# A change to a kernel

A Trainium2 kernel in raw Bass. Each change is traced through the code before it is run; then its result is given, and at the end why.

## The inputs

The reference program's inputs, by name, type and shape:

~~~text
x: float32 [50000, 128]
src: int32 [25000]
dst: int32 [25000]
edge_type_9: int32 [25000]
edge_weight1: float32 [25000, 1]
L0_gnn_W: float32 [128, 256]
L1_gnn_bn0_gamma: float32 [128]
L1_gnn_bn0_beta: float32 [128]
L1_gnn_W1: float32 [128, 128]
L1_gnn_b1: float32 [128]
L1_gnn_bn1_gamma: float32 [128]
L1_gnn_bn1_beta: float32 [128]
L1_gnn_W2: float32 [128, 128]
L1_gnn_b2: float32 [128]
L1_gnn_bn2_gamma: float32 [128]
L1_gnn_bn2_beta: float32 [128]
L2_gnn_W: float32 [128, 128]
L2_gnn_b: float32 [128]
L3_gnn_W_msg: float32 [128, 128]
L3_gnn_b_msg: float32 [128]
L3_gnn_edge_embed: float32 [9, 128]
L3_gnn_W_ih: float32 [384, 128]
L3_gnn_W_hh: float32 [384, 128]
L3_gnn_b_ih: float32 [384]
L3_gnn_b_hh: float32 [384]
~~~

## The kernel

This version passes the check below. Parts that the changes do not touch are left out, as marked.

~~~python
import numpy as np
import concourse.bass as bass
from concourse import mybir
N_NODES, N_EDGES, F = 50000, 25000, 128
P = 128
STEPS = 49
NT = 8
ET = 4
NODE_TILES, EDGE_TILES = STEPS * NT, STEPS * ET
NPAD, EPAD = NODE_TILES * P, EDGE_TILES * P
W1C = F + 4
NTYPES = 9
# ... lines 13 to 19 stand in the diff
class Stage:
    def __init__(self, nc, name, per):
        self.sem = nc.alloc_semaphore(name)
        self.per = per
    def before(self, phase):
        return sum(STEPS * self.per.get(p, 0) for p in PHASES[:PHASES.index(phase)])
    def at(self, phase, step, k=None):
        per = self.per[phase]
        return step * per + (self.before(phase) + (per if k is None else k))
    def end(self, phase):
        return self.before(phase) + STEPS * self.per.get(phase, 0)
class Slots:
    def __init__(self, nc, name, per, n):
        own = [nc.alloc_semaphore(f"{name}{s}") for s in range(n)]
        self.sems = own * (4 // n)
# ... lines 35 to 37 left out
    def at(self, phase, q, s, back=0):
        q, s = q + (s - back) // 4 if (s - back) // 4 else q, (s - back) % 4
        per = 16 * self.per[phase]
        return q * (per * (4 // self.n)) + (self.before(phase, s) + per * (s // self.n + 1))
    def end(self, phase, s):
        return self.before(phase, s) + 16 * self.per.get(phase, 0) * len(range(s % self.n, STEPS, self.n))
def steps(eng, *stages):
    longest = max(lag for lag, _ in stages)
    first = (4 + longest + 3) // 4
    def turn(t):
        for lag, body in stages:
            if 0 <= t - lag < STEPS:
                body(t - lag, (t - lag) // 4, (t - lag) % 4)
    for t in range(4 * first):
        turn(t)
    with eng.Fori(first, STEPS // 4) as group:
        for i in range(4):
            for lag, body in stages:
                back = (i - lag) // 4
                body(group * 4 + (i - lag), group + back if back else group, (i - lag) % 4)
    for t in range(STEPS - 1, STEPS + longest):
        turn(t)
def early(step, n):
    return isinstance(step, int) and step < n
def build(nc, x, gidx_d, dst_d, nxt_d, typ_d, wgt_d, dstrow_d, WaT, WbT, W1, W2, WL2T, WmT, WihT, WhhT,
# ... lines 63 to 66 left out
    add, sub, mul, mx, eq = ALU.add, ALU.subtract, ALU.mult, ALU.max, ALU.is_equal
    def sb(name, shape, dt=f32):
        return nc.alloc_sbuf_tensor(name, shape, dt)
# ... lines 70 to 80 left out
    iota_lo, iota_hi = sb("iota_lo", [P, P]), sb("iota_hi", [P, NODE_TILES])
# ... lines 82 to 84 left out
    emb_sb, bmsg_sb = sb("emb_sb", [NTYPES, F]), sb("bmsg_sb", [NTYPES, F])
# ... lines 86 to 93 left out
    hi_f, lo_f = sb("hi_f", [P, EDGE_TILES]), sb("lo_f", [P, EDGE_TILES])
# ... lines 95 to 97 left out
    drow = [sb(f"drow{s}", [P, 1 + ET * P], i32) for s in range(4)]
# ... lines 99 to 108 left out
    def four(name, shape, n, dt=f32):
        return [sb(f"{name}{s}", shape, dt) for s in range(n)] * (4 // n)
# ... lines 111 to 114 left out
    nstd, nrs, nbias = sb("nstd", [P, NT]), four("nrs", [P, NT], 2), four("nbias", [P, NT], 2)
    zb = four("z", [P, NT, F], 4)
    zT = four("zT", [P, NT * F], 2)
    yout = four("yout", [P, NT, W1C], 4)
    hbuf = four("hbuf", [P, NT, F + 1], 2)
    aT = four("aT", [P, NT * F], 2)
    rn = [sb(f"rn{g}", [P, 4 * P]) for g in range(2)]
    hmn = [sb(f"hmn{g}", [P, 4 * P]) for g in range(2)]
    upd = four("upd", [P, 2, 4 * P], 2)
    grow, srow = four("grow", [P, ET], 4, u32), four("srow", [P, ET], 2, u32)
    msg = [b[:, 0:ET, :] for b in zb]
    sel = [b[:, ET:2 * ET, :] for b in zb]
    msgw = [b[:, 0:ET, :] for b in yout]
# ... lines 128 to 142 stand in the diff
    tp_ps, y_ps, gram_ps = bank[0:2], bank[2:4], bank[7]
    deg_ps = bank[6]
    zT_ps, aT_ps, back_ps = bank[0], bank[2], [bank[3], bank[1]]
    r_ps, hn_ps, in_ps, u_ps = bank[4:8]
    D = DENSE
    loaded = Slots(nc, "loaded", {p: 1 for p in ["E0"] + D}, 4)
    agg_in = Slots(nc, "agg_in", {p: 1 for p in D}, 4)
    stored = Slots(nc, "stored", {p: 1 for p in D}, 4)
    gathered = Slots(nc, "gathered", {p: ET for p in EDGE}, 4)
    scattered = Slots(nc, "scattered", {p: ET for p in EDGE}, 2)
    drow_in = Slots(nc, "drow_in", {p: 1 for p in EDGE}, 4)
    idx_ok, srow_ok = (Stage(nc, n, {p: 1 for p in EDGE}) for n in ("idx_ok", "srow_ok"))
    cols_ok = Stage(nc, "cols_ok", {p: 3 for p in EDGE})
    estats = Stage(nc, "estats", {p: ET for p in LN_EDGE})
    emoments = Stage(nc, "emoments", {p: ET for p in LN_EDGE})
    ers_ok = Stage(nc, "ers_ok", {p: 1 for p in LN_EDGE})
    eww_ok = Stage(nc, "eww_ok", {p: 1 for p in EDGE})
    centred = Stage(nc, "centred", {p: ET for p in LN_EDGE})
    scaled = Stage(nc, "scaled", {"E1": ET, "E2": 1, "E4": ET})
# ... lines 162 to 177 stand in the diff
               "A3": ((MEAN, mean), (RSTD, rstd), (AGG, sqd), (SELF, dinv2)),
               "A5": ((AGG, sqd), (SELF, dinv2)), "A6": ((RSTD, rstd), (BIAS, mbias)),
               "A7": (), "A8": ((RSTD, rstd), (BIAS, mbias))}
    ncols_ok = Stage(nc, "ncols_ok", {p: len(COLUMNS[p]) for p in D})
    z_ok = Stage(nc, "z_ok", {p: NT for p in ("A1", "A3", "A6", "A8")})
    agg_ok = Stage(nc, "agg_ok", {"A1": NT, "A3": NT, "A5": NT, "A6": 2, "A7": 1})
    tp_done = Stage(nc, "tp_done", {"A1": 2, "A3": 2, "A5": 2, "A8": 4})
    zT_raw = Stage(nc, "zT_raw", {"A3": 2})
    zT_ok = Stage(nc, "zT_ok", {"A1": 2, "A3": 2, "A5": 2, "A8": 4})
    y_done = Stage(nc, "y_done", {"A1": 2, "A3": 2, "A5": 2, "A8": NT})
    y_raw = Stage(nc, "y_raw", {"A3": NT, "A5": NT, "A6": 2})
    y_ok = Stage(nc, "y_ok", {"A1": 2, "A3": 1, "A5": 1, "A6": 1, "A7": 1, "A8": 2})
    gelu_ok = Stage(nc, "gelu_ok", {"A7": 1})
# ... lines 191 to 193 left out
    nstd_ok = Stage(nc, "nstd_ok", {"A1": 1})
    nrs_ok = Stage(nc, "nrs_ok", {"A1": 1})
    nbias_ok = Stage(nc, "nbias_ok", {"A1": 1})
    h_ok = Stage(nc, "h_ok", {"A1": NT})
    gram_done = Stage(nc, "gram_done", {"A1": 1, "A3": 1, "A5": 1})
    gate_ok = Stage(nc, "gate_ok", {"A8": 4})
    hn_ok = Stage(nc, "hn_ok", {"A8": 2})
    nin_ok = Stage(nc, "nin_ok", {"A8": 2})
    tanh_ok = Stage(nc, "tanh_ok", {"A8": 2})
    hmn_ok = Stage(nc, "hmn_ok", {"A8": 2})
    zhn_ok = Stage(nc, "zhn_ok", {"A8": 2})
    nzh_ok = Stage(nc, "nzh_ok", {"A8": 2})
    back_done = Stage(nc, "back_done", {"A8": 2})
# ... lines 207 to 214 stand in the diff
    READY = 1
    W_DMAS, E_DMAS = 8 + 2 + 1 + 3, 6
    MOM_OF = {"E0": 0, "A6": 1, "A7": 2}
    WEIGHT_LAG = {"E0": 3, "E1": 3, "E2": 3, "E3": 4, "E4": 4}
    COEF_OF = {"A1": 0, "A3": 1, "A5": 2}
    SRC = {"E0": x, "E1": x1_d, "E2": t1_d, "E3": x2_d, "E4": x3_d}
    XIN = {"A1": x, "A3": x1_d, "A5": t1_d, "A6": x1_d, "A7": x2_d, "A8": x3_d}
    DIN = {"A1": agg_d, "A3": agg_d, "A5": agg_d, "A6": t2_d, "A7": agg_d, "A8": agg_d}
    OUT = {"A1": x1_d, "A3": t1_d, "A5": t2_d, "A6": x2_d, "A7": x3_d, "A8": out}
    EW = {"E0": wb, "E1": w1, "E2": w2, "E3": wl2}
    NW = {"A1": wa, "A3": w1, "A5": w2}
    def held(eng, semaphore, value):
# ... lines 227 to 233 stand in the diff
        for s in range(landed.n):
            held(eng, landed.sems[s], landed.end(last, s))
        if last in COEF_OF:
            held(eng, coef_ready, COEF_OF[last] + 1)
    with nc.Block() as block:
        @block.sync
        def _(sp):
            for a, b in ((gidx, gidx_d), (dst_i, dst_d), (nxt_i, nxt_d), (typ_i, typ_d), (wgt, wgt_d)):
                sp.dma_start(a[:], b).then_inc(edges_in, 16)
            sp.dma_start(vec[:], vecs).then_inc(edges_in, 16)
            for a, b in ((wa, WaT), (wb, WbT), (w1, W1), (w2, W2), (wl2, WL2T), (wm, WmT), (wih, WihT), (whh, WhhT)):
                sp.dma_start(a[:], b).then_inc(weights_in, 16)
            sp.dma_start(emb_sb[:], emb).then_inc(weights_in, 16)
            sp.dma_start(bmsg_sb[:], rows[3:4, :].to_broadcast([NTYPES, F])).then_inc(weights_in, 16)
            sp.dma_start(gb[:], gate_biases).then_inc(weights_in, 16)
            for i in range(3):
                sp.dma_start(row[:, i, :], rows[i:i + 1, :].to_broadcast([P, F])).then_inc(weights_in, 16)
            def transfers(ph):
# ... lines 252 to 254 left out
                def load(c, q, s):
                    if not early(c, 4):
                        if ph == "E0":
                            held(sp, nstats.sem, nstats.at(ph, c - 4))
                        else:
                            held(sp, y_ok.sem, y_ok.at(ph, c - 4))
                    sp.dma_start(xin[s][:], src[c]).then_inc(loaded.sems[s], 16)
                    if ph != "E0":
# ... lines 263 to 268 stand in the diff
                def store(c, q, s):
                    held(sp, y_ok.sem, y_ok.at(ph, c))
                    width = W1C if ph == "A1" else F
                    sp.dma_start(ov[c], yout[s][:, :, 0:width]).then_inc(stored.sems[s], 16)
                if ph == "E0":
                    steps(sp, (0, destinations), (1, load))
                elif ph in EDGE:
                    steps(sp, (0, destinations))
                elif ph == "A8":
# ... lines 278 to 284 stand in the diff
                sp.wait_ge(stored.sems[s], stored.end("A8", s))
        @block.gpsimd
        def _(pool):
            nc.gpsimd.memset(ident[:], 0.0).then_inc(consts, 1)
            nc.gpsimd.memset(ones[:], 1.0).then_inc(consts, 1)
            nc.gpsimd.iota(iota_lo[:], [[1, P]], base=0, channel_multiplier=0,
                           allow_small_or_imprecise_dtypes=True).then_inc(consts, 1)
            nc.gpsimd.iota(iota_hi[:], [[1, NODE_TILES]], base=0, channel_multiplier=0,
# ... lines 293 to 299 left out
            def edge(ph):
                table = SRC[ph]
                def gather(c, q, s):
                    if not early(c, 4):
                        held(pool, gathered.sems[s], gathered.at(ph, q, s, 4))
                        held(pool, seg_done.sem, seg_done.at(ph, c - 4))
                    nc.gpsimd.tensor_copy(grow[s][:], gidx[:, bass.ds(c * ET, ET)]).then_inc(idx_ok.sem, 1)
                    held(pool, idx_ok.sem, idx_ok.at(ph, c))
                    for k in range(ET):
                        to = msgw[s][:, k, :] if ph == "E1" else msg[s][:, k, :]
                        pool.indirect_dma_start(
                            out=to, out_offset=None, in_=table,
                            in_offset=bass.IndirectOffsetOnAxis(ap=grow[s][:, k:k + 1], axis=0),
                        ).then_inc(gathered.sems[s], 16)
                def scatter(c, q, s):
                    if not early(c, 2):
                        held(pool, scattered.sems[s], scattered.at(ph, q, s, 2))
                    nc.gpsimd.tensor_copy(srow[s][:], scat[:, bass.ds(c * ET, ET)]).then_inc(srow_ok.sem, 1)
                    held(pool, srow_ok.sem, srow_ok.at(ph, c))
                    held(pool, res_ok.sem, res_ok.at(ph, c))
                    for k in range(ET):
                        src = res[s][:, k, :]
                        pool.indirect_dma_start(
                            out=agg_d, out_offset=bass.IndirectOffsetOnAxis(ap=srow[s][:, k:k + 1], axis=0),
# ... lines 324 to 332 stand in the diff
                elif ph == "A6":
                    def body(c, q, s):
                        held(pool, agg_in.sems[s], agg_in.at("A6", q, s))
                        nc.gpsimd.tensor_tensor(din[s][:], din[s][:], a_row[2][:, None, :].to_broadcast([P, NT, F]),
                                                mul).then_inc(agg_ok.sem, 1)
                        held(pool, agg_ok.sem, agg_ok.at("A6", c, 1))
                        nc.gpsimd.tensor_tensor(din[s][:], din[s][:], c_row[2][:, None, :].to_broadcast([P, NT, F]),
                                                add).then_inc(agg_ok.sem, 1)
                    steps(pool, (0, body))
        @block.scalar
        def _(act):
# ... lines 344 to 350 left out
            def edge(ph):
                def std(c, q, s):
                    act.wait_ge(emoments.sem, emoments.at(ph, c))
                    root(estd[:], emv[:, :, 1]).then_inc(estd_ok.sem, 1)
                def middle(c, q, s):
                    if ph == "E3":
                        act.wait_ge(seg_ok.sem, seg_ok.at(ph, c))
                        if not early(c, 2):
                            act.wait_ge(out_done.sem, out_done.at(ph, c - 2))
                        nc.scalar.activation(act_in[s], segT[s], ACT.Gelu_apprx_tanh).then_inc(act_ok.sem, 1)
# ... lines 361 to 380 stand in the diff
                    act.wait_ge(agg_in.sems[s], agg_in.at(ph, q, s))
                    act.wait_ge(ncols_ok.sem, ncols_ok.at(ph, c))
                    for k in range(NT):
                        nc.scalar.mul(din[s][:, k, :], din[s][:, k, :], ncol[s][:, 2, k:k + 1]).then_inc(agg_ok.sem, 1)
                def rows(c, q, s, tiles=range(NT)):
                    act.wait_ge(loaded.sems[s], loaded.at(ph, q, s))
                    act.wait_ge(ncols_ok.sem, ncols_ok.at(ph, c))
                    if not early(c, 4):
                        last = tp_done if ph == "A8" else y_ok
                        act.wait_ge(last.sem, last.at(ph, c - 4))
# ... lines 391 to 393 left out
                def transposed(c, q, s):
                    if not early(c, 2):
                        act.wait_ge(y_done.sem, y_done.at(ph, c - 2))
                    for g in range(2):
                        cols = slice(g * 4 * F, (g + 1) * 4 * F)
# ... lines 399 to 402 left out
                        else:
                            ready_to = zT_raw if ph == "A3" else zT_ok
                            nc.scalar.activation(zT[s][:, cols], tp_ps[g][:], ACT.Relu).then_inc(ready_to.sem, 1)
                    if ph == "A3":
                        for g in range(2):
                            cols = slice(g * 4 * F, (g + 1) * 4 * F)
# ... lines 409 to 416 left out
                def std(c, q, s):
# ... lines 418 to 426 left out
                def gates(c, q, s, g):
# ... lines 428 to 430 left out
                    nc.scalar.activation(rn[g][:], r_ps[:], ACT.Sigmoid, bias=gb[:, 0:1]).then_inc(gate_ok.sem, 1)
# ... lines 432 to 435 left out
                def new(c, q, s, g):
                    act.wait_ge(nin_ok.sem, nin_ok.at(ph, c, g + 1))
                    nc.scalar.activation(rn[g][:], rn[g][:], ACT.Tanh, bias=gb[:, 2:3]).then_inc(tanh_ok.sem, 1)
                def turned(c, q, s, g):
# ... lines 440 to 442 left out
                    cols = slice(g * 4 * P, (g + 1) * 4 * P)
                    act.wait_ge(tp_done.sem, tp_done.at(ph, c, 2 * g + 1))
                    nc.scalar.copy(zT[s][:, cols], zT_ps[:]).then_inc(zT_ok.sem, 1)
                    act.wait_ge(tp_done.sem, tp_done.at(ph, c, 2 * g + 2))
                    nc.scalar.copy(aT[s][:, cols], aT_ps[:]).then_inc(zT_ok.sem, 1)
# ... lines 448 to 451 left out
                if ph == "A1":
                    steps(act, (4, std), (1, scale), (2, transposed), (4, norm))
                elif ph in ("A3", "A5"):
                    steps(act, (1, scale), (2, transposed))
                elif ph == "A6":
                    steps(act, (1, rows))
                elif ph == "A7":
                    steps(act, (1, gelu))
                else:
# ... lines 461 to 467 stand in the diff
                    if ph == "E0":
                        act.wait_ge(degs, 2)
                        nc.scalar.activation(sqd[:], sqd[:], ACT.Sqrt).then_inc(degs, 1)
                else:
# ... lines 472 to 480 left out
        def _(pe):
            pe.wait_ge(consts, 7)
            pe.wait_ge(weights_in, 16 * W_DMAS)
            def edge(ph):
                def message(c, q, s):
                    pe.wait_ge(act_ok.sem, act_ok.at(ph, c))
# ... lines 487 to 493 stand in the diff
                    if ph in ("E1", "E2"):
                        pe.wait_ge(msg_ok.sem, msg_ok.at(ph, c))
                    elif ph == "E4":
                        pe.wait_ge(scaled.sem, scaled.at(ph, c))
                        pe.wait_ge(onehot_ok.sem, onehot_ok.at(ph, c))
                        if not start:
                            pe.wait_ge(act_ok.sem, act_ok.at(ph, c - 1))
                    else:
                        pe.wait_ge(centred.sem, centred.at(ph, c))
                    if not early(c, 2):
                        if ph == "E4":
                            pe.wait_ge(act_ok.sem, act_ok.at(ph, c - 2))
                        else:
                            pe.wait_ge(seg_ok.sem, seg_ok.at(ph, c - 2))
                    if ph == "E4":
                        for k in range(ET):
                            nc.tensor.matmul(cnt_ps[0:NTYPES, k * P:(k + 1) * P], onehot[s][:, k, :], sel[s][:, k, :],
                                             start=True, stop=True)
                    for k in range(ET):
# ... lines 513 to 524 stand in the diff
                    else:
                        pe.wait_ge(seg_ok.sem, seg_ok.at(ph, c))
                    if not early(c, 2):
                        pe.wait_ge(res_ok.sem, res_ok.at(ph, c - 2))
                    src = (act_in if ph == "E3" else segT)[s]
                    for k in range(ET):
                        o, i = out_ps[s][:, k * F:(k + 1) * F], src[:, k * P:(k + 1) * P]
                        last = nc.tensor.transpose(o, i, ident[:]) if ph == "E4" else \
                            nc.tensor.matmul(o, i, EW[ph][:], start=True, stop=True)
                    last.then_inc(out_done.sem, 1)
                if ph == "E4":
                    steps(pe, (3, message), (4, weight), (1, sums))
                else:
                    steps(pe, (WEIGHT_LAG[ph], weight), (1, sums))
            def dense(ph):
                def transposes(c, q, s):
                    for g in range(2):
                        if ph == "A5":
                            pe.wait_ge(loaded.sems[s], loaded.at(ph, q, s))
                        else:
                            pe.wait_ge(z_ok.sem, z_ok.at(ph, c, 4 * g + 4))
                        if not early(c, 1):
                            pe.wait_ge((zT_raw if ph == "A3" else zT_ok).sem,
                                       (zT_raw if ph == "A3" else zT_ok).at(ph, c - 1, g + 1))
                        for k in range(4 * g, 4 * g + 4):
                            src = xin[s] if ph == "A5" else zb[s]
                            last = nc.tensor.transpose(tp_ps[g][:, k % 4 * P:(k % 4 + 1) * P], src[:, k, :], ident[:])
                        last.then_inc(tp_done.sem, 1)
                def products(c, q, s):
                    for g in range(2):
# ... lines 555 to 561 left out
                        for k in range(4 * g, 4 * g + 4):
                            o = y_ps[g][:, k % 4 * F:(k % 4 + 1) * F]
                            nc.tensor.matmul(o, zT[s][:, k * P:(k + 1) * P], NW[ph][:], start=True, stop=False)
                            last = nc.tensor.matmul(o, ident[:], din[s][:, k, :], start=False, stop=True)
                        last.then_inc(y_done.sem, 1)
                def turn(c, q, s, g):
                    for i, (ps, rows) in enumerate(((zT_ps, zb[s]), (aT_ps, din[s]))):
                        if i == 0:
                            pe.wait_ge(z_ok.sem, z_ok.at(ph, c, 4 * g + 4))
                        else:
                            pe.wait_ge(agg_in.sems[s], agg_in.at(ph, q, s))
# ... lines 573 to 576 left out
                        for k in range(4):
                            last = nc.tensor.transpose(ps[:, k * P:(k + 1) * P], rows[:, 4 * g + k, :], ident[:])
                        last.then_inc(tp_done.sem, 1)
                def gate_products(c, q, s, g):
                    pe.wait_ge(zT_ok.sem, zT_ok.at(ph, c, 2 * g + 2))
                    h, a = (b[s][:, g * 4 * P:(g + 1) * 4 * P] for b in (zT, aT))
                    for ps, parts, reader, k in (
# ... lines 584 to 590 left out
                        for j, (w, x_, i) in enumerate(parts):
                            last = nc.tensor.matmul(ps[:], w[:, i * F:(i + 1) * F], x_, start=j == 0,
                                                    stop=j == len(parts) - 1)
                        last.then_inc(y_done.sem, 1)
                def back(c, q, s, g):
# ... lines 596 to 598 left out
                    for k in range(4):
                        last = nc.tensor.transpose(back_ps[g][:, k * F:(k + 1) * F], upd[s][:, g, k * P:(k + 1) * P],
                                                   ident[:])
                    last.then_inc(back_done.sem, 1)
                def half(body, g):
                    return lambda c, q, s: body(c, q, s, g)
                def gram(c, q, s):
                    if ph == "A1":
# ... lines 607 to 609 left out
                    r = hbuf[s] if ph == "A1" else yout[s]
                    for k in range(NT):
                        last = nc.tensor.matmul(gram_ps[:, 0:F + 1], r[:, k, 0:F], r[:, k, 0:F + 1],
                                                start=early(c, 1) and k == 0, stop=False,
                                                skip_group_check=True)
                    last.then_inc(gram_done.sem, 1)
                if ph == "A8":
                    steps(pe, (3, half(gate_products, 0)), (4, half(back, 0)), (4, half(back, 1)), (2, half(turn, 0)),
                          (3, half(gate_products, 1)), (2, half(turn, 1)))
                elif ph == "A1":
# ... lines 620 to 626 stand in the diff
                elif ph in ("A1", "A3", "A5", "A8"):
                    dense(ph)
                if ph in COEF_OF:
                    pe.wait_ge(coef, 9 * COEF_OF[ph] + 9)
                    nc.tensor.matmul(bank[6][:, 0:F], ones[:], diag_a[:], start=True, stop=True)
                    nc.tensor.matmul(bank[6][:, F:2 * F], ones[:], diag_c[:], start=True, stop=True).then_inc(coef_rows, 1)
        @block.vector
        def _(dve):
# ... lines 635 to 662 left out
            def moments(ph, c, rows_of):
# ... lines 664 to 666 left out
                if not early(c, 1):
# ... lines 668 to 670 left out
            def keep(ph, c):
                held(dve, nmoments.sem, nmoments.at(ph, c))
                v.tensor_copy(mean[:, bass.ds(c * NT, NT)], nmv[:, :, 0]).then_inc(kept.sem, 1)
                v.tensor_copy(rstd[:, bass.ds(c * NT, NT)], nmv[:, :, 1]).then_inc(kept.sem, 1)
            def edge(ph):
# ... lines 676 to 689 stand in the diff
                        return
                    raw = msgw[s] if ph == "E1" else msg[s]
                    dve.wait_ge(gathered.sems[s], gathered.at(ph, q, s))
                    for k in range(ET):
                        v.bn_stats(est[:, k, :], raw[:, k, 0:F]).then_inc(estats.sem, 1)
# ... lines 695 to 697 left out
                def front(c, q, s):
                    m = msg[s]
                    raw = msgw[s] if ph == "E1" else m
                    if ph not in LN_EDGE:
                        dve.wait_ge(gathered.sems[s], gathered.at(ph, q, s))
                    else:
                        dve.wait_ge(emoments.sem, emoments.at(ph, c))
                        if ph == "E1" and not early(c, 4):
                            dve.wait_ge(seg_done.sem, seg_done.at(ph, c - 4))
                        for k in range(ET):
                            v.tensor_scalar(m[:, k, :], raw[:, k, 0:F], emv[:, k, 0:1], 0.0, sub, mx)\
                                .then_inc(centred.sem, 1)
                        dve.wait_ge(estd_ok.sem, estd_ok.at(ph, c))
# ... lines 711 to 716 stand in the diff
                        v.tensor_copy(eww[:], raw[:, :, F]).then_inc(eww_ok.sem, 1)
                        v.tensor_copy(dinv_src[:, bass.ds(c * ET, ET)], raw[:, :, F])
                    elif ph == "E2":
                        v.tensor_copy(eww[:], ecol[s][:, 1, :]).then_inc(eww_ok.sem, 1)
                    elif ph == "E3":
                        v.tensor_tensor(eww[:], ers[:], ecol[s][:, 1, :], mul).then_inc(eww_ok.sem, 1)
                    else:
                        v.memset(eww[:], 1.0).then_inc(eww_ok.sem, 1)
                    if ph == "E1":
                        dve.wait_ge(centred.sem, centred.at(ph, c))
                        for k in range(ET):
                            v.scalar_tensor_tensor(m[:, k, :], m[:, k, :], ers[:, k:k + 1], a_row[0][:], mul, mul)\
# ... lines 729 to 732 left out
                    elif ph == "E2":
# ... lines 734 to 736 left out
                        v.tensor_tensor(m, m, c_row[1][:, None, :].to_broadcast([P, ET, F]), add)\
                            .then_inc(msg_ok.sem, 1)
                    elif ph == "E4":
                        dve.wait_ge(centred.sem, centred.at(ph, c))
                        for k in range(ET):
                            v.tensor_scalar(m[:, k, :], m[:, k, :], ers[:, k:k + 1], None, mul).then_inc(scaled.sem, 1)
                        if not early(c, 2):
                            dve.wait_ge(seg_done.sem, seg_done.at(ph, c - 2))
                        for k in range(ET):
                            v.tensor_scalar(onehot[s][:, k, :], iota_lo[:, 0:NTYPES], ecol[s][:, 2, k:k + 1], None, eq)\
                                .then_inc(onehot_ok.sem, 1)
                    dve.wait_ge(eww_ok.sem, eww_ok.at(ph, c))
                    if not early(c, 4):
                        held(dve, seg_done.sem, seg_done.at(ph, c - 4))
# ... lines 751 to 767 stand in the diff
                        dve.wait_ge(msg_done.sem, msg_done.at(ph, c))
                        ps = msg_ps
# ... lines 770 to 776 stand in the diff
                        if k > 0:
                            carry = segT[s][:, k * P - 1:k * P]
                            held(dve, seg_ok.sem, seg_ok.at(ph, c, k))
                        elif start:
                            carry = zero_col[:]
# ... lines 782 to 791 stand in the diff
                        keep(ph, c - 1)
                    dve.wait_ge(loaded.sems[s], loaded.at(ph, q, s))
# ... lines 794 to 800 stand in the diff
                    keep(ph, STEPS - 1)
            def dense(ph):
                def columns(c, q, s):
                    if not early(c, 4):
                        last = z_ok if ph == "A8" else y_ok
                        held(dve, last.sem, last.at(ph, c - 4))
                    for i, a in COLUMNS[ph]:
                        v.tensor_copy(ncol[s][:, i, :], a[:, bass.ds(c * NT, NT)]).then_inc(ncols_ok.sem, 1)
                def front(c, q, s):
                    if ph in ("A1", "A3"):
                        held(dve, ncols_ok.sem, ncols_ok.at(ph, c))
                        dve.wait_ge(loaded.sems[s], loaded.at(ph, q, s))
                        if not early(c, 4):
                            held(dve, tp_done.sem, tp_done.at(ph, c - 4))
                        for k in range(NT):
                            v.tensor_scalar(zb[s][:, k, :], xin[s][:, k, :], ncol[s][:, 0, k:k + 1],
                                            ncol[s][:, 1, k:k + 1], sub, mul).then_inc(z_ok.sem, 1)
                    if ph == "A7":
                        dve.wait_ge(agg_in.sems[s], agg_in.at(ph, q, s))
                        v.tensor_tensor(din[s][:], din[s][:], row[:, 2:3, :].to_broadcast([P, NT, F]), add)\
                            .then_inc(agg_ok.sem, 1)
                def back(c, q, s):
                    X, Dn, Y, z = xin[s], din[s], yout[s], zb[s]
                    if not early(c, 4):
                        held(dve, stored.sems[s], stored.at(ph, q, s, 4))
# ... lines 826 to 829 left out
                    if ph == "A1":
                        v.tensor_copy(Y[:, :, F:W1C], ncol[s][:, 3, :, None].to_broadcast([P, NT, 4]))
                        for g in range(2):
                            ks = slice(4 * g, 4 * g + 4)
                            dve.wait_ge(y_done.sem, y_done.at(ph, c, g + 1))
                            v.scalar_tensor_tensor(Y[:, ks, 0:F], y_ps[g][:].rearrange("p (k f) -> p k f", f=F), 0.0,
                                                   X[:, ks, :], mx, add).then_inc(y_ok.sem, 1)
                    if ph in ("A3", "A5"):
                        for k in range(NT):
                            dve.wait_ge(y_done.sem, y_done.at(ph, c, k // 4 + 1))
                            v.scalar_tensor_tensor(Y[:, k, 0:F], y_ps[k // 4][:, k % 4 * F:(k % 4 + 1) * F],
                                                   ncol[s][:, 3, k:k + 1], row[:, 0 if ph == "A3" else 1, :],
                                                   mul, add).then_inc(y_raw.sem, 1)
# ... lines 843 to 849 left out
                    if ph == "A6":
# ... lines 851 to 854 left out
                        v.tensor_tensor(z[:], z[:], X[:], add).then_inc(y_raw.sem, 1)
                        dve.wait_ge(y_raw.sem, y_raw.at(ph, c, 2))
                        dve.wait_ge(agg_ok.sem, agg_ok.at(ph, c))
                        v.tensor_tensor(Y[:, :, 0:F], z[:], Dn[:], add).then_inc(y_ok.sem, 1)
                    if ph == "A7":
                        dve.wait_ge(gelu_ok.sem, gelu_ok.at(ph, c))
                        v.tensor_tensor(Y[:, :, 0:F], z[:], X[:], add).then_inc(y_ok.sem, 1)
# ... lines 862 to 864 left out
                def candidate(c, q, s, g):
                    dve.wait_ge(gate_ok.sem, gate_ok.at(ph, c, 2 * g + 1))
                    dve.wait_ge(y_done.sem, y_done.at(ph, c, 4 * g + 2))
                    v.scalar_tensor_tensor(rn[g][:], hn_ps[:], gb[:, 5:6], rn[g][:], add, mul).then_inc(hn_ok.sem, 1)
                    dve.wait_ge(hn_ok.sem, hn_ok.at(ph, c, g + 1))
                    dve.wait_ge(y_done.sem, y_done.at(ph, c, 4 * g + 3))
                    v.tensor_tensor(rn[g][:], rn[g][:], in_ps[:], add).then_inc(nin_ok.sem, 1)
                def mix(c, q, s, g):
# ... lines 873 to 877 left out
                    v.tensor_tensor(u, d, u, mul).then_inc(zhn_ok.sem, 1)
                    dve.wait_ge(zhn_ok.sem, zhn_ok.at(ph, c, g + 1))
                    v.tensor_tensor(u, u, n, add).then_inc(nzh_ok.sem, 1)
                def new_rows(c, q, s, g):
                    if not early(c, 4):
                        held(dve, stored.sems[s], stored.at(ph, q, s, 4))
                    ks = slice(4 * g, 4 * g + 4)
                    dve.wait_ge(back_done.sem, back_done.at(ph, c, g + 1))
                    v.tensor_tensor(yout[s][:, ks, 0:F], back_ps[g][:].rearrange("p (k f) -> p k f", f=F),
                                    xin[s][:, ks, :], add).then_inc(y_ok.sem, 1)
                def half(body, g):
                    return lambda c, q, s: body(c, q, s, g)
                def tail(c, q, s):
# ... lines 891 to 902 left out
                    v.tensor_copy(rstd[:, bass.ds(c * NT, NT)], nrs[s][:]).then_inc(kept.sem, 1)
                    v.tensor_copy(mbias[:, bass.ds(c * NT, NT)], nbias[s][:]).then_inc(kept.sem, 1)
                later = 2 if ph in ("A6", "A7") else 3
                stages = [(0, columns), (1, front)]
# ... lines 907 to 909 left out
                if ph == "A8":
                    stages = [(3, half(candidate, 0)), (4, half(mix, 1)), (4, half(new_rows, 0)), (4, half(new_rows, 1)),
                              (3, half(mix, 0)), (3, half(candidate, 1)), (0, columns)]
                steps(dve, *stages)
            def roots(ph):
                i = MOM_OF[ph]
                held(dve, kept.sem, kept.end(ph))
# ... lines 917 to 920 left out
                v.scalar_tensor_tensor(mbias[:], mean[:], -1.0, rstd[:], mul, mul).then_inc(mom, 1)
                dve.wait_ge(mom, 3 * i + 3)
            def coefficients(ph):
# ... lines 924 to 929 left out
                dve.wait_ge(gram_done.sem, gram_done.end(ph))
# ... lines 931 to 937 left out
                one(v.tensor_tensor(a_col[i][:], bn_col[:, 5:6], vec[:, 2 * i:2 * i + 1], mul))
                one(v.scalar_tensor_tensor(c_col[i][:], a_col[i][:], bn_col[:, 0:1], vec[:, 2 * i + 1:2 * i + 2], mul, sub))
                v.tensor_scalar(diag_a[:], ident[:], a_col[i][:], None, mul)
                v.tensor_scalar(diag_c[:], ident[:], c_col[i][:], -1.0, mul, mul).then_inc(coef, 1)
                k[0] += 1
                dve.wait_ge(coef, k[0])
                v.tensor_scalar(c_col[i][:], c_col[i][:], -1.0, None, mul)
                dve.wait_ge(coef_rows, i + 1)
                v.tensor_copy(a_row[i][:], bank[6][:, 0:F]).then_inc(coef_end, 1)
                v.tensor_copy(c_row[i][:], bank[6][:, F:2 * F]).then_inc(coef_end, 1)
                dve.wait_ge(coef_end, 2 * i + 2)
                if i == 2:
# ... lines 950 to 961 stand in the diff
                        dve.wait_ge(degs, 3)
                        v.tensor_scalar(rdeg[:], deg[:], 1.0, None, mx).then_inc(degs, 1)
                        dve.wait_ge(degs, 4)
                        v.reciprocal(rdeg[:], rdeg[:]).then_inc(degs, 1)
                        v.reciprocal(dinv[:], sqd[:]).then_inc(degs, 1)
                        v.tensor_scalar(dinv2[:], deg[:], 1.0, None, add).then_inc(degs, 1)
# ... lines 968 to 971 left out
                else:
                    gate(dve, ph)
                    if ph in ("A3", "A5"):
# ... lines 975 to 980 left out
                    if ph in COEF_OF:
                        if ph == "A1":
                            for s in range(4):
                                held(dve, stored.sems[s], stored.end("A1", s))
                        coefficients(ph)
_OUT = "out_dram"
def kernel(**inputs):
# ... lines 988 to 998 left out
    drow = np.full((1, 1 + EPAD), DST_NONE, dst.dtype)
    drow[0, 0] = DST_NONE + 1
# ... lines 1001 to 1020 left out
    args = [nc.dram_tensor(f"in_{n}", a.shape, mybir.dt.from_np(a.dtype), kind="ExternalInput").ap()
            for n, a in arrays.items()]
    args.append(nc.dram_tensor(_OUT, (NPAD, F), mybir.dt.float32, kind="ExternalOutput").ap())
# ... lines 1024 to 1026 left out
~~~

## The check

Each version is built for the chip and then run in the instruction-level simulator with its race detector on. The run must end, and the outputs must be finite and agree with the reference within bounds. A version can fail by a data race, a semaphore race, a deadlock, NaN or inf, wrong values, a read of memory that it has not written, or a refusal by the build. The simulator fills memory that was never written with NaN and refuses most reads of bytes that still belong to an earlier tile.

## Change 1, to the kernel above

~~~diff
--- before.py
+++ after.py
@@ -13,7 +13,7 @@
 EPS = 1e-5
 DST_NONE = 60000
 LAST_ROWS = N_NODES - (NODE_TILES - 2) * P
-PHASES = ["E0", "A1", "E1", "A3", "E2", "A5", "A6", "E3", "A7", "E4", "A8"]
+PHASES = ["D0", "E0", "A1", "E1", "A3", "E2", "A5", "A6", "E3", "A7", "E4", "A8"]
 EDGE = ["E0", "E1", "E2", "E3", "E4"]
 LN_EDGE = ["E0", "E1", "E3", "E4"]
 DENSE = ["A1", "A3", "A5", "A6", "A7", "A8"]
@@ -128,15 +128,14 @@
     segT = [b[:, 0:ET * P] for b in zT]
     act_in = [b[:, ET * P:2 * ET * P] for b in zT]
     ecol = four("ecol", [P, 3, ET], 4)
-    lastcol = four("lastcol", [P, ET], 4)
     est, emv = sb("est", [P, ET, 6]), sb("emv", [P, ET, 2])
     estd, ers, eww = sb("estd", [P, ET]), sb("ers", [P, ET]), sb("eww", [P, ET])
     onehot = four("onehot", [P, ET, NTYPES], 2)
-    cmask = sb("cmask", [P, P])
-    cnt = sb("cnt", [NTYPES, ET * P])
+    first = [hmn[0], hmn[1], rn[0], rn[1]]
+    cnt = four("cnt", [NTYPES, ET * P], 2)
     res = four("res", [P, ET, F], 2)
-    oh_lo, oh_hi = sb("oh_lo", [P, ET, P], bf16), sb("oh_hi", [P, ET, NODE_TILES], bf16)
-    digit = sb("digit", [P, 2, ET])
+    oh_lo, oh_hi = four("oh_lo", [P, ET, P], 2, bf16), four("oh_hi", [P, ET, NODE_TILES], 2, bf16)
+    high, low = four("high", [P, ET], 2), four("low", [P, ET], 2)
     bank = [nc.alloc_psum_tensor(f"bank{i}", [P, 512], f32) for i in range(8)]
     seg_ps, out_ps = bank[0:2] * 2, bank[2:4] * 2
     cnt_ps, msg_ps = bank[4], bank[5]
@@ -162,16 +161,17 @@
     msg_ok = Stage(nc, "msg_ok", {"E1": 1, "E2": 1})
     sel_ok = Stage(nc, "sel_ok", {p: ET for p in EDGE})
     onehot_ok = Stage(nc, "onehot_ok", {"E4": ET})
-    mask_ok = Stage(nc, "mask_ok", {p: ET for p in EDGE})
+    mask_ok = Stage(nc, "mask_ok", {p: 1 for p in EDGE})
     seg_ok = Stage(nc, "seg_ok", {p: ET for p in EDGE})
     res_ok = Stage(nc, "res_ok", {p: 1 for p in EDGE})
-    oh_ok = Stage(nc, "oh_ok", {"E0": 2 * ET})
+    high_ok, low_ok = Stage(nc, "high_ok", {"D0": 1}), Stage(nc, "low_ok", {"D0": 1})
+    hi_ok, lo_ok = Stage(nc, "hi_ok", {"D0": ET}), Stage(nc, "lo_ok", {"D0": ET})
     estd_ok = Stage(nc, "estd_ok", {p: 1 for p in LN_EDGE})
     act_ok = Stage(nc, "act_ok", {"E3": 1, "E4": 2})
     seg_done = Stage(nc, "seg_done", {p: 1 for p in EDGE})
     msg_done = Stage(nc, "msg_done", {"E4": 1})
     out_done = Stage(nc, "out_done", {p: 1 for p in EDGE})
-    deg_done = Stage(nc, "deg_done", {"E0": 1})
+    deg_done = Stage(nc, "deg_done", {"D0": 1})
     ST = ["E0", "A1", "A6", "A7"]
     MEAN, RSTD, AGG, SELF, BIAS = range(5)
     COLUMNS = {"A1": ((MEAN, mean), (RSTD, rstd), (AGG, rdeg), (SELF, dinv)),
@@ -207,8 +207,6 @@
     mom, mom_std = sem("mom"), sem("mom_std")
     consts, weights_in, edges_in = sem("consts"), sem("weights_in"), sem("edges_in")
     filled, prep, ready, degs = sem("filled"), sem("prep"), sem("ready"), sem("degs")
-    digits_ok = Stage(nc, "digits_ok", {"E0": 2})
-    last_ok = Stage(nc, "last_ok", {p: 1 for p in EDGE})
     coef_end, ones_ok = sem("coef_end"), sem("ones_ok")
     coef, coef_std, coef_rows, coef_ready, passed = (sem("coef"), sem("coef_std"), sem("coef_rows"),
                                                      sem("coef_ready"), sem("passed"))
@@ -227,7 +225,7 @@
         eng.wait_ge(semaphore, value)
         eng.sem_inc(passed, 1)
     def gate(eng, phase):
-        if phase == "E0":
+        if PHASES.index(phase) <= 1:
             return
         last = PHASES[PHASES.index(phase) - 1]
         landed = scattered if last in EDGE else stored
@@ -263,6 +261,7 @@
                         sp.dma_start(din[s][:], other[c]).then_inc(agg_in.sems[s], 16)
                 def destinations(c, q, s):
                     if not early(c, 4):
+                        held(sp, sel_ok.sem, sel_ok.at(ph, c - 4))
                         held(sp, mask_ok.sem, mask_ok.at(ph, c - 4))
                     sp.dma_start(drow[s][:], dstrow_d[0:1, bass.ds(c * (ET * P), 1 + ET * P)].to_broadcast([P, 1 + ET * P]))\
                         .then_inc(drow_in.sems[s], 16)
@@ -278,7 +277,7 @@
                     steps(sp, (0, load), (4, store))
                 else:
                     steps(sp, (0, load), (3, store))
-            for ph in PHASES:
+            for ph in PHASES[1:]:
                 gate(sp, ph)
                 transfers(ph)
             for s in range(4):
@@ -324,9 +323,21 @@
                             in_=src, in_offset=None, bounds_check=NPAD - 1, oob_is_err=False,
                         ).then_inc(scattered.sems[s], 16)
                 steps(pool, (0, gather), (WEIGHT_LAG[ph] + 1, scatter))
+            def low_columns(c, q, s):
+                if not early(c, 2):
+                    held(pool, lo_ok.sem, lo_ok.at("D0", c - 2))
+                nc.gpsimd.tensor_copy(low[s][:], lo_f[:, bass.ds(c * ET, ET)]).then_inc(low_ok.sem, 1)
+            def low_digits(c, q, s):
+                held(pool, low_ok.sem, low_ok.at("D0", c))
+                if not early(c, 2):
+                    held(pool, deg_done.sem, deg_done.at("D0", c - 2))
+                for k in range(ET):
+                    nc.gpsimd.tensor_scalar(oh_lo[s][:, k, :], iota_lo[:], low[s][:, k:k + 1], None, eq)\
+                        .then_inc(lo_ok.sem, 1)
             held(pool, ready, READY)
+            steps(pool, (1, low_digits), (0, low_columns))
             held(pool, filled, 16 * STEPS)
-            for ph in PHASES:
+            for ph in PHASES[1:]:
                 gate(pool, ph)
                 if ph in EDGE:
                     edge(ph)
@@ -361,20 +372,20 @@
                     else:
                         act.wait_ge(seg_done.sem, seg_done.at(ph, c))
                         if not early(c, 2):
-                            act.wait_ge(msg_done.sem, msg_done.at(ph, c - 1))
+                            act.wait_ge(msg_done.sem, msg_done.at(ph, c - 2))
                         nc.scalar.copy(act_in[s], seg_ps[s][:]).then_inc(act_ok.sem, 1)
-                        nc.scalar.copy(cnt[:], cnt_ps[0:NTYPES, :]).then_inc(act_ok.sem, 1)
+                        nc.scalar.copy(cnt[s][:], cnt_ps[0:NTYPES, :]).then_inc(act_ok.sem, 1)
                 def result(c, q, s):
                     if not early(c, 2):
                         act.wait_ge(scattered.sems[s], scattered.at(ph, q, s, 2))
                     act.wait_ge(out_done.sem, out_done.at(ph, c))
                     nc.scalar.copy(res[s][:].rearrange("p k f -> p (k f)"), out_ps[s][:]).then_inc(res_ok.sem, 1)
                 stages = []
-                if ph in LN_EDGE:
-                    stages.append((0, std))
                 if ph in ("E3", "E4"):
                     stages.append((3 if ph == "E3" else 2, middle))
                 stages.append((WEIGHT_LAG[ph], result))
+                if ph in LN_EDGE:
+                    stages.append((0, std))
                 steps(act, *stages)
             def dense(ph):
                 def scale(c, q, s):
@@ -461,7 +472,7 @@
                     steps(act, (3, half(gates, 0)), (1, rows_half(0)), (3, half(new, 0)), (2, half(turned, 0)),
                           (3, half(gates, 1)), (1, rows_half(1)), (3, half(new, 1)), (2, half(turned, 1)))
             act.wait_ge(weights_in, 16 * W_DMAS)
-            for ph in PHASES:
+            for ph in PHASES[1:]:
                 gate(act, ph)
                 if ph in EDGE:
                     edge(ph)
@@ -487,7 +498,7 @@
                     if not early(c, 1):
                         pe.wait_ge(seg_ok.sem, seg_ok.at(ph, c - 1))
                     nc.tensor.matmul(msg_ps[:], wm[:], act_in[s], start=True, stop=False)
-                    nc.tensor.matmul(msg_ps[:], emb_sb[:], cnt[:], start=False, stop=True).then_inc(msg_done.sem, 1)
+                    nc.tensor.matmul(msg_ps[:], emb_sb[:], cnt[s][:], start=False, stop=True).then_inc(msg_done.sem, 1)
                 def sums(c, q, s):
                     start = early(c, 1)
                     pe.wait_ge(sel_ok.sem, sel_ok.at(ph, c))
@@ -513,12 +524,6 @@
                         last = nc.tensor.matmul(seg_ps[s][:, k * P:(k + 1) * P], msg[s][:, k, :], sel[s][:, k, :],
                                                 start=True, stop=True)
                     last.then_inc(seg_done.sem, 1)
-                    if ph == "E0":
-                        pe.wait_ge(oh_ok.sem, oh_ok.at(ph, c))
-                        for k in range(ET):
-                            last = nc.tensor.matmul(deg_ps[:, 0:NODE_TILES], oh_lo[:, k, :], oh_hi[:, k, :],
-                                                    start=start and k == 0, stop=False, skip_group_check=True)
-                        last.then_inc(deg_done.sem, 1)
                 def weight(c, q, s):
                     if ph == "E3":
                         pe.wait_ge(act_ok.sem, act_ok.at(ph, c))
@@ -620,7 +625,15 @@
                     steps(pe, (3, products), (2, transposes), (5, gram))
                 else:
                     steps(pe, (3, products), (2, transposes), (4, gram))
-            for ph in PHASES:
+            def degrees(c, q, s):
+                pe.wait_ge(lo_ok.sem, lo_ok.at("D0", c))
+                pe.wait_ge(hi_ok.sem, hi_ok.at("D0", c))
+                for k in range(ET):
+                    last = nc.tensor.matmul(deg_ps[:, 0:NODE_TILES], oh_lo[s][:, k, :], oh_hi[s][:, k, :],
+                                            start=early(c, 1) and k == 0, stop=False, skip_group_check=True)
+                last.then_inc(deg_done.sem, 1)
+            steps(pe, (0, degrees))
+            for ph in PHASES[1:]:
                 gate(pe, ph)
                 if ph in EDGE:
                     edge(ph)
@@ -676,14 +689,10 @@
                 def columns(c, q, s):
                     if not early(c, 4):
                         held(dve, sel_ok.sem, sel_ok.at(ph, c - 4))
-                        held(dve, mask_ok.sem, mask_ok.at(ph, c - 4))
                     v.tensor_copy(ecol[s][:, 0, :], dst_f[:, bass.ds(c * ET, ET)]).then_inc(cols_ok.sem, 1)
                     v.tensor_copy(ecol[s][:, 1, :], (dinv_src if ph == "E2" else wgt)[:, bass.ds(c * ET, ET)])\
                         .then_inc(cols_ok.sem, 1)
                     v.tensor_copy(ecol[s][:, 2, :], typ_f[:, bass.ds(c * ET, ET)]).then_inc(cols_ok.sem, 1)
-                    held(dve, drow_in.sems[s], drow_in.at(ph, q, s))
-                    v.tensor_copy(lastcol[s][:], drow[s][:, 0:ET * P].rearrange("p (k q) -> p k q", q=P)[:, :, 0])\
-                        .then_inc(last_ok.sem, 1)
                 def statistics(c, q, s):
                     columns(c, q, s)
                     if ph not in LN_EDGE:
@@ -711,6 +720,7 @@
                         v.reciprocal(ers[:], estd[:]).then_inc(ers_ok.sem, 1)
                         dve.wait_ge(ers_ok.sem, ers_ok.at(ph, c))
                     held(dve, cols_ok.sem, cols_ok.at(ph, c))
+                    held(dve, drow_in.sems[s], drow_in.at(ph, q, s))
                     if ph == "E0":
                         v.tensor_copy(eww[:], ers[:]).then_inc(eww_ok.sem, 1)
                     elif ph == "E1":
@@ -751,17 +761,12 @@
                     for k in range(ET):
                         v.tensor_scalar(sel[s][:, k, :], drow[s][:, k * P + 1:k * P + 1 + P],
                                         ecol[s][:, 0, k:k + 1], eww[:, k:k + 1], eq, mul).then_inc(sel_ok.sem, 1)
-                def digits(c, q, s):
-                    if not early(c, 1):
-                        held(dve, deg_done.sem, deg_done.at(ph, c - 1))
-                    v.tensor_copy(digit[:, 0, :], hi_f[:, bass.ds(c * ET, ET)]).then_inc(digits_ok.sem, 1)
-                    v.tensor_copy(digit[:, 1, :], lo_f[:, bass.ds(c * ET, ET)]).then_inc(digits_ok.sem, 1)
-                    held(dve, digits_ok.sem, digits_ok.at(ph, c))
-                    for k in range(ET):
-                        v.tensor_scalar(oh_hi[:, k, :], iota_hi[:], digit[:, 0, k:k + 1], None, eq)\
-                            .then_inc(oh_ok.sem, 1)
-                        v.tensor_scalar(oh_lo[:, k, :], iota_lo[:], digit[:, 1, k:k + 1], None, eq)\
-                            .then_inc(oh_ok.sem, 1)
+                    if not early(c, 4):
+                        held(dve, seg_ok.sem, seg_ok.at(ph, c - 4))
+                    v.tensor_tensor(first[s][:].rearrange("p (k q) -> p k q", q=P),
+                                    drow[s][:, 1:1 + ET * P].rearrange("p (k q) -> p k q", q=P),
+                                    drow[s][:, 0:ET * P].rearrange("p (k q) -> p k q", q=P)[:, :, 0:1]
+                                    .to_broadcast([P, ET, P]), eq).then_inc(mask_ok.sem, 1)
                 def totals(c, q, s):
                     start = early(c, 1)
                     if ph == "E4":
@@ -770,7 +775,7 @@
                     else:
                         dve.wait_ge(seg_done.sem, seg_done.at(ph, c))
                         ps = seg_ps[s]
-                    held(dve, last_ok.sem, last_ok.at(ph, c))
+                    held(dve, mask_ok.sem, mask_ok.at(ph, c))
                     if not early(c, 2):
                         held(dve, out_done.sem, out_done.at(ph, c - 2))
                     for k in range(ET):
@@ -782,10 +787,8 @@
                         else:
                             carry = segT[(s + 3) % 4][:, ET * P - 1:ET * P]
                             held(dve, seg_ok.sem, seg_ok.at(ph, c - 1))
-                        v.tensor_scalar(cmask[:], drow[s][:, k * P + 1:k * P + 1 + P],
-                                        lastcol[s][:, k:k + 1], carry, eq, mul).then_inc(mask_ok.sem, 1)
-                        dve.wait_ge(mask_ok.sem, mask_ok.at(ph, c, k + 1))
-                        v.tensor_tensor(segT[s][:, k * P:(k + 1) * P], ps[:, k * P:(k + 1) * P], cmask[:], add)\
+                        cols = slice(k * P, (k + 1) * P)
+                        v.scalar_tensor_tensor(segT[s][:, cols], first[s][:, cols], carry, ps[:, cols], mul, add)\
                             .then_inc(seg_ok.sem, 1)
                 def input_moments(c, q, s):
                     if not early(c, 1):
@@ -794,7 +797,7 @@
                     moments(ph, c, lambda k: xin[s][:, k, :])
                 stages = [(1, front), (3 if ph == "E4" else 2, totals)]
                 if ph == "E0":
-                    stages += [(1, digits), (1, input_moments)]
+                    stages.append((1, input_moments))
                 stages.append((0, statistics))
                 steps(dve, *stages)
                 if ph == "E0":
@@ -950,12 +953,24 @@
                     v.tensor_tensor(c_row[2][:], c_row[2][:], c_row[0][:], add).then_inc(coef_end, 1)
                     dve.wait_ge(coef_end, 7)
                 dve.sem_inc(coef_ready, 1)
-            for ph in PHASES:
+            def high_columns(c, q, s):
+                if not early(c, 2):
+                    held(dve, hi_ok.sem, hi_ok.at("D0", c - 2))
+                v.tensor_copy(high[s][:], hi_f[:, bass.ds(c * ET, ET)]).then_inc(high_ok.sem, 1)
+            def high_digits(c, q, s):
+                held(dve, high_ok.sem, high_ok.at("D0", c))
+                if not early(c, 2):
+                    held(dve, deg_done.sem, deg_done.at("D0", c - 2))
+                for k in range(ET):
+                    v.tensor_scalar(oh_hi[s][:, k, :], iota_hi[:], high[s][:, k:k + 1], None, eq)\
+                        .then_inc(hi_ok.sem, 1)
+            steps(dve, (1, high_digits), (0, high_columns))
+            for ph in PHASES[1:]:
                 if ph in EDGE:
                     gate(dve, ph)
                     edge(ph)
                     if ph == "E0":
-                        dve.wait_ge(deg_done.sem, deg_done.end("E0"))
+                        dve.wait_ge(deg_done.sem, deg_done.end("D0"))
                         v.tensor_copy(deg[:], deg_ps[:, 0:NODE_TILES]).then_inc(degs, 1)
                         dve.wait_ge(degs, 1)
                         v.tensor_scalar(sqd[:], deg[:], 1.0, None, add).then_inc(degs, 1)
~~~

### Trace

1. The diff, in order:
 - `PHASES` gains "D0" at index 0.
 - Buffers: `lastcol`, `cmask`, `digit` go. `first` aliases `hmn[0..1]`, `rn[0..1]`. `cnt`, `oh_lo`, `oh_hi` become two-slot. `high`, `low` are new.
 - Stages: `mask_ok` 1 per step. `high_ok`, `low_ok` (1), `hi_ok`, `lo_ok` (ET) replace `oh_ok`, `digits_ok`. `deg_done` moves to D0. `last_ok` goes.
 - `gate` returns for index <= 1, and phase loops run over `PHASES[1:]`.
 - SP `destinations` adds a `sel_ok` wait.
 - Pool runs `low_digits` and `low_columns` before the `filled` wait.
 - ACT `middle` waits `msg_done` c-2, copies to `cnt[s]`, and `std` moves last.
 - PE reads `cnt[s]`. `degrees` moves out of `sums`.
 - DVE: `columns` loses its `mask_ok` wait, `front` takes the `drow_in` wait and the mask, `totals` fuses two instructions into one, and `high_digits` is new.

2. Phase bookkeeping. No per-step table shown names D0 except the five new entries, so `before("E0")` is 0 for the old stages. `deg_done.end("D0")` = 49, and the DVE waits for exactly that. `gate` for E0 (index 1) returns as before; A1 still looks back at E0. `Slots.before` is left out; existing `per` tables already omit phases.

3. D0 trips. `steps` with lags 1 and 0 gives `first` = 2: static turns 0..7, groups 2..11, tail turns 48 and 49. With i=0 in group 2, lag 1 gives c=7, s=3. At t=49, c=48, s=0. PE with lag 0 has `first` = 1: turns 0..3, groups 1..11, t=48. All 49 steps are covered once on each engine.

4. Can D0 deadlock? Turn t runs `low_digits(t-1)` then `low_columns(t)`. `low_columns(2)` waits `lo_ok.at("D0", 0)` = 4, made in turn 1, already past. `low_digits(2)` waits `deg_done` = 1. PE `degrees(0)` needs `lo_ok` 4 and `hi_ok` 4, both made by turn 1. For c=48 the wait is `deg_done` 47. Nothing points forward.

5. Are D0 slots safe? `low[s]` is rewritten after all four `lo_ok` of c-2, and read only after `held(pool, low_ok.sem, ...)`, which meets the Trainium skill's GPSIMD warning that consecutive Pool instructions are not ordered across cores. `oh_lo[s]` is rewritten after `deg_done` c-2. The DVE side mirrors it. Pool touches only SBUF. `tensor_scalar` takes a [P,1] fp32 scalar and writes bf16 0/1, exact.

6. Who writes `iota_lo`, `iota_hi`, `lo_f`, `hi_f` before these earlier reads? Pool writes the iotas with `consts` increments. Pool enters D0 after `held(pool, ready, READY)`; the DVE enters after its preparation. The preparation, lines 635 to 662, and Pool lines 293 to 299 are left out, so whether they wait on `consts` and where `ready` is raised cannot be read. Pool already relied on `ready` before using `scat`. No printed line shows a missing order, but this stays an open risk.

7. Degree accumulation. `deg_ps` is bank 6, 392 columns, under 512. Only c=0, k=0 has start; the rest accumulate. E0 uses banks 0 to 3, so bank 6 survives until the DVE copies it after `deg_done` 49. The next use, coefficient rows, comes after A1.

8. The mask. `drow[s]` has 513 int32. Block k compares columns k*128+1..k*128+128 with column k*128, the same column the removed `lastcol` took. Shapes are [128,4,128] with a step-0 operand; values up to 60001 are exact in fp32. Output is 512 fp32, the size of `rn[g]` and `hmn[g]`.

9. Is `drow` safe? Front holds `drow_in.at(ph, q, s)` before `sel` and the mask. SP overwrites at c after `sel_ok` c-4 (all four) and `mask_ok` c-4. `totals` no longer reads it. For c=4 this needs `mask_ok` 1, from `front(0)`, DVE turn 1: no cycle.

10. Is `first` safe? `front(c)` holds `seg_ok` c-4 before writing; `totals(c)` holds `mask_ok` c before reading. In E4, `totals(c-4)` is DVE turn c-1 and `front(c)` turn c+1. Across phases, printed uses of `rn`, `hmn` are A8, behind the gate on E4 scatters, which follow `res_ok`, `out_done` and `seg_ok`.

11. Fused totals: `first * carry + ps` equals the old two instructions. One tensor is PSUM, one SBUF, carry is an SBUF [P,1] pointer, so the Trainium skill's limit of one PSUM tensor input holds. Carry reads are still held on `seg_ok`.

12. `columns` lost the `mask_ok` wait. Could `ecol[s]` be rewritten under an E4 `onehot` read, which comes before `sel`? In DVE turn c-1, `totals(c-4)` waits `msg_done` c-4; PE reached that after `sums(c-4)`, which waited `onehot_ok`. That wait precedes `columns(c)` in turn c. The other `ecol` reads end at `eww_ok` or `sel_ok`.

13. `cnt`. `middle(2)` waits `msg_done(0)`, after which message 0 has read `cnt[0]` and `act_in[0]`. `middle(1)` uses slot 1, so it does not disturb message 0 even without a wait. `cnt_ps` is protected by `sums(c)` waiting `act_ok` c-1. `message` reads `cnt[s]` after both `act_ok` increments.

14. `std` last on ACT: can a ring form? E0 turn t: `result(t-3)` needs `weight(t-3)` in PE turn t, which needs `seg_ok(t-3)` from DVE turn t-1, which needs `std(t-2)` at most. E4 turn t: `result(t-4)` needs `message(t-3)`, then `weight(t-4)`; these need `act_ok(t-3)` and `seg_ok(t-4)`, both turn t-1. E3: `middle(t-3)` needs `seg_ok(t-3)` from DVE turn t-1. `scattered(t-5)` in E0 comes from Pool turn t-1. None needs `std(t)`.

15. Space grows by about 5.7 KB a partition; the total cannot be formed with allocations left out. Semaphores grow by one.

16. Weighing: no printed line gives a certain fault. The riskiest new access is the Pool read of `lo_f` and `iota_lo`, closed by `held(pool, ready, READY)` as far as printed; the riskiest visible reuse is `first`, closed by the `seg_ok` c-4 hold. The forecast is that the version passes, with a race in the early D0 reads as the main alternative.

Verdict before the run: it passes the check (chance of passing: 80 in 100).

### Result

The version passed the check.

## Why change 1 passed

A near version failed with a data race:

~~~text
RaceCondition: Single-core race (core 0)
WRITE(cnt) without proper synchronization with prior op READ(cnt) which is PE instruction #6492, but this WRITE is only synchronized with PE instructions through #6490.
Prior Instruction I-11120 :  PE Matmult out=[dt.float32@bank5_set:[[512, 128], [1, 512]]] in=[dt.float32@cnt_set:[[512, 9], [1, 512]], dt.float32@emb_sb_set:[[128, 9], [1, 128]]] start_tensor_calc=False stop_tensor_calc=True tile_size=(32, 128) tile_position=(0, 0)  update:S[msg_done]++1
Current Instruction I-7041 : ACT TensorCopy out=[dt.float32@cnt_set:[[512, 9], [1, 512]]] in=[dt.float32@bank4_set:[[512, 9], [1, 512]]]  update:S[act_ok]++1
~~~

From that version to this one (the hunks that bear on the fault; one other is left out):

~~~diff
--- before.py
+++ after.py
@@ -132,6 +132,6 @@
     estd, ers, eww = sb("estd", [P, ET]), sb("ers", [P, ET]), sb("eww", [P, ET])
     onehot = four("onehot", [P, ET, NTYPES], 2)
-    first = [hmn[0], hmn[1]] * 2
-    cnt = sb("cnt", [NTYPES, ET * P])
+    first = [hmn[0], hmn[1], rn[0], rn[1]]
+    cnt = four("cnt", [NTYPES, ET * P], 2)
     res = four("res", [P, ET, F], 2)
     oh_lo, oh_hi = four("oh_lo", [P, ET, P], 2, bf16), four("oh_hi", [P, ET, NODE_TILES], 2, bf16)
@@ -373,7 +373,7 @@
                         act.wait_ge(seg_done.sem, seg_done.at(ph, c))
                         if not early(c, 2):
-                            act.wait_ge(msg_done.sem, msg_done.at(ph, c - 1))
+                            act.wait_ge(msg_done.sem, msg_done.at(ph, c - 2))
                         nc.scalar.copy(act_in[s], seg_ps[s][:]).then_inc(act_ok.sem, 1)
-                        nc.scalar.copy(cnt[:], cnt_ps[0:NTYPES, :]).then_inc(act_ok.sem, 1)
+                        nc.scalar.copy(cnt[s][:], cnt_ps[0:NTYPES, :]).then_inc(act_ok.sem, 1)
                 def result(c, q, s):
                     if not early(c, 2):
@@ -499,5 +499,5 @@
                         pe.wait_ge(seg_ok.sem, seg_ok.at(ph, c - 1))
                     nc.tensor.matmul(msg_ps[:], wm[:], act_in[s], start=True, stop=False)
-                    nc.tensor.matmul(msg_ps[:], emb_sb[:], cnt[:], start=False, stop=True).then_inc(msg_done.sem, 1)
+                    nc.tensor.matmul(msg_ps[:], emb_sb[:], cnt[s][:], start=False, stop=True).then_inc(msg_done.sem, 1)
                 def sums(c, q, s):
                     start = early(c, 1)
~~~

The place most likely to break is `middle` in E4 overwriting `cnt` while `message` still reads it. Two lines keep it: `cnt = four("cnt", [NTYPES, ET * P], 2)` puts steps 0 and 1 in different buffers, and `msg_done.at(ph, c - 2)` guards every reuse from step 2 on, where `early(c, 2)` no longer skips the wait.

The near version kept one `cnt` and waited for `c - 1`, but under the same `early(c, 2)`, so `middle(1)` wrote with no wait on `message(0)`. The message names the pair: the `msg_done` matmul #6492 reading `cnt`, and an ACT copy ordered only through #6490. The step is likely c=1, the only one after 0 that skips the wait.

The kernel before change 1 had the same lines. There ACT ran `(0, std)` first, so `std(3)` preceded `middle(1)`. It waits `emoments`, which DVE turn 3 makes after `totals(0)`, itself waiting `msg_done` of step 0. Change 1 moves `std` last, which removes that order; the second buffer replaces it.

The deciding rule comes from the code and the message: a write must be ordered after the last read of the same buffer.

On a chip. No chip run of this version is shown, and a pass in the simulator leaves that open.

The trace in hindsight. Step 13 decided it: slot 1 for `middle(1)` is exactly what the near version lacked; its `middle(2)` already waited for `msg_done` of step 1, and with two buffers `msg_done` of step 0 is enough. Step 14 tested the moved `std` for rings and did not record that its old position also ordered `middle(1)` after `message(0)`. Steps 2, 6, 10 and 15 rested partly on left-out lines. The pass settles step 6's doubt about the early `iota_lo` and `lo_f` reads for the simulator, and that the build found room despite step 15's unformed total.

To carry over. When a stage is moved within an engine's turn, list which waits it carried for the stages behind it, and check the first trips where an `early` test skips the explicit wait against the number of buffers.
